# A change to a kernel

A Trainium2 kernel in Tile for eight cores. Each change is traced through the code before it is run; then its result is given, and at the end why.

## The inputs

From the reference program:

~~~python
kernel_name = 'mk_conv_seq_d2_conv_nchw512_r4_6c5825'
~~~

The reference program's inputs, by name, type and shape, before any split over the cores:

~~~text
x: bfloat16 [32, 128, 32, 32]
L0_conv_gn_w: bfloat16 [128]
L0_conv_gn_b: bfloat16 [128]
L0_conv_qkv_w: bfloat16 [384, 128]
L0_conv_qkv_b: bfloat16 [384]
L0_conv_proj_w: bfloat16 [128, 128]
L0_conv_proj_b: bfloat16 [128]
L1_conv_Wq: bfloat16 [16, 128]
L1_conv_bq: bfloat16 [16]
L1_conv_Wk: bfloat16 [16, 128]
L1_conv_bk: bfloat16 [16]
L1_conv_Wv: bfloat16 [128, 128]
L1_conv_bv: bfloat16 [128]
L1_conv_gamma: bfloat16 [1]
~~~

## The kernel

This version passes the check below.

~~~python
from concourse import mybir
import concourse.bass as bass
from concourse.masks import make_identity
BF = mybir.dt.bfloat16
F32 = mybir.dt.float32
FR = mybir.dt.float32r
ACTF = mybir.ActivationFunctionType
OP = mybir.AluOpType
AX = mybir.AxisListType
NB = 4
N = 1024
C = 128
HN = 512
SCALE = float(C) ** -0.5
def input_shard_spec():
    return {"x": (("core_a", "core_b", "hbm"), None, None, None)}
def col(ap):
    return ap.unsqueeze(1)
def merge(*gens):
    state = [[g, n, 0] for g, n in gens]
    while state:
        state.sort(key=lambda s: (s[2] + 1) / s[1])
        s = state[0]
        try:
            next(s[0])
            s[2] += 1
        except StopIteration:
            state.remove(s)
def kernel(tc, ins, outs):
    nc = tc.nc
    ins = {k: v[tuple(slice(None) for _ in v.shape)] for k, v in ins.items()}
    out = outs[0][:, :, :, :]
    x_in = ins["x"].rearrange("b c h w -> c b (h w)")
    out_v = out.rearrange("(r b) c h w -> b c r (h w)", r=8)
    from contextlib import ExitStack
    with ExitStack() as es:
        cst = es.enter_context(tc.sbuf_pool(name="cst", bufs=1))
        wk = es.enter_context(tc.sbuf_pool(name="wk", bufs=2))
        pp = es.enter_context(tc.sbuf_pool(name="pp", bufs=3))
        big = es.enter_context(tc.psum_pool(name="big", bufs=3))
        sml = es.enter_context(tc.psum_pool(name="sml", bufs=2))
        xs = []
        for b in range(NB):
            t = cst.tile([C, N], BF, name=f"x{b}")
            xs.append(t)
        nc.sync.dma_start(out=xs[0][:], in_=x_in[:, 0, :])
        w3 = cst.tile([C, 3, C], BF, name="w3")
        nc.scalar.dma_start(out=w3[:], in_=ins["L0_conv_qkv_w"].rearrange("(t p) c -> p t c", p=C))
        pw = cst.tile([C, C], BF, name="pw")
        nc.sync.dma_start(out=pw[:], in_=ins["L0_conv_proj_w"])
        vecs = cst.tile([C, 8], BF, name="vecs")
        nc.scalar.dma_start(out=vecs[:, 0:1], in_=col(ins["L0_conv_gn_w"]))
        nc.scalar.dma_start(out=vecs[:, 1:2], in_=col(ins["L0_conv_gn_b"]))
        nc.scalar.dma_start(out=vecs[:, 2:5], in_=ins["L0_conv_qkv_b"].rearrange("(t p) -> p t", p=C))
        nc.gpsimd.dma_start(out=vecs[:, 5:6], in_=col(ins["L0_conv_proj_b"]))
        nc.gpsimd.dma_start(out=vecs[:, 6:7], in_=col(ins["L1_conv_bv"]))
        nc.gpsimd.dma_start(out=vecs[:, 7:8], in_=ins["L1_conv_gamma"].unsqueeze(1).to_broadcast([C, 1]))
        wqk = cst.tile([16, 2, C], BF, name="wqk")
        nc.sync.dma_start(out=wqk[:, 0, :], in_=ins["L1_conv_Wq"])
        nc.sync.dma_start(out=wqk[:, 1, :], in_=ins["L1_conv_Wk"])
        wv1 = cst.tile([C, C], BF, name="wv1")
        nc.sync.dma_start(out=wv1[:], in_=ins["L1_conv_Wv"])
        for b in range(1, NB):
            nc.sync.dma_start(out=xs[b][:], in_=x_in[:, b, :])
        bqk = cst.tile([C, 2], BF, name="bqk")
        nc.gpsimd.memset(bqk[:], 0.0)
        for i, nm in enumerate(("L1_conv_bq", "L1_conv_bk")):
            for j in range(4):
                nc.gpsimd.dma_start(out=bqk[32 * j + 1:32 * j + 17, i:i + 1], in_=col(ins[nm]))
        ident = cst.tile([C, C], BF, name="ident")
        make_identity(nc, ident[:])
        g4 = cst.tile([C, 32, 4], F32, name="g4")
        nc.gpsimd.memset(g4[:], 0.25)
        nc.gpsimd.affine_select(out=g4[:], in_=g4[:], compare_op=OP.is_ge, fill=0.0, base=0,
                                pattern=[[-4, 32], [0, 4]], channel_multiplier=1)
        nc.gpsimd.affine_select(out=g4[:], in_=g4[:], compare_op=OP.is_ge, fill=0.0, base=3,
                                pattern=[[4, 32], [0, 4]], channel_multiplier=-1)
        sel = cst.tile([C, 4, 32], BF, name="sel")
        nc.gpsimd.memset(sel[:], 0.0)
        nc.gpsimd.memset(sel[:, :, 0:1], 1.0)
        vf = cst.tile([C, 8], F32, name="vf")
        nc.vector.tensor_copy(vf[:], vecs[:])
        bqkf = cst.tile([C, 2], F32, name="bqkf")
        nc.vector.tensor_copy(bqkf[:], bqk[:])
        for j in range(4):
            nc.vector.memset(bqkf[32 * j:32 * j + 1, 1:2], 1.0)
        mhalf = cst.tile([C, NB], F32, name="mhalf")
        nc.gpsimd.memset(mhalf[:], -0.5)
        hs = [None] * NB
        def gnorm(lo, hi):
            k = hi - lo
            ms = wk.tile([C, NB, 2], F32, name="ms")
            for b in range(lo, hi):
                st = wk.tile([C, 2, 6], F32, name="st")
                for i in range(2):
                    nc.vector.bn_stats(st[:, i, :], xs[b][:, i * HN:(i + 1) * HN])
                nc.vector.bn_aggr(ms[:, b - lo, :], st[:])
            sq = wk.tile([C, NB], F32, name="sq")
            nc.vector.tensor_mul(sq[:, :k], ms[:, :k, 0], ms[:, :k, 0])
            nc.vector.tensor_add(ms[:, :k, 1], ms[:, :k, 1], sq[:, :k])
            gp = sml.tile([C, 512], F32, name="sm")
            nc.tensor.matmul(gp[:, 0:2 * k], g4[:].rearrange("p a b -> p (a b)"),
                             ms[:, :k, :].rearrange("p a b -> p (a b)"), start=True, stop=True)
            gm = wk.tile([C, NB, 2], F32, name="gm")
            nc.vector.tensor_copy(gm[:, :k, :], gp[:, 0:2 * k].rearrange("p (a b) -> p a b", b=2))
            ve = wk.tile([C, NB], F32, name="ve")
            nc.vector.tensor_mul(sq[:, :k], gm[:, :k, 0], gm[:, :k, 0])
            nc.vector.scalar_tensor_tensor(ve[:, :k], gm[:, :k, 1], 1e-5, sq[:, :k], OP.add, OP.subtract)
            rs = wk.tile([C, NB], F32, name="rs")
            nc.gpsimd.tensor_tensor(rs[:, :k], ve[:, :k], mhalf[:, :k], OP.pow)
            aa = wk.tile([C, NB], F32, name="aa")
            bb = wk.tile([C, NB], F32, name="bb")
            nc.vector.tensor_scalar(aa[:, :k], rs[:, :k], vf[:, 0:1], None, OP.mult)
            nc.vector.tensor_mul(bb[:, :k], gm[:, :k, 0], aa[:, :k])
            nc.vector.tensor_scalar(bb[:, :k], bb[:, :k], -1.0, vf[:, 1:2], OP.mult, OP.add)
            for b in range(lo, hi):
                h = cst.tile([C, N], BF, name=f"h{b}")
                nc.vector.tensor_scalar(h[:], xs[b][:], aa[:, b - lo:b - lo + 1], bb[:, b - lo:b - lo + 1], OP.mult, OP.add)
                hs[b] = h
        gnorm(0, 1)
        p0 = sml.tile([C, 512], F32, name="sm")
        nc.tensor.matmul(p0[:, 0:128], w3[:, 0, :], w3[:, 1, :], start=True, stop=True)
        nc.tensor.matmul(p0[:, 128:129], w3[:, 1, :], vecs[:, 2:3], start=True, stop=True)
        a0 = cst.tile([C, C], BF, name="a0")
        nc.vector.tensor_scalar(a0[:], p0[:, 0:128], SCALE, None, OP.mult)
        u0 = cst.tile([C, 1], F32, name="u0")
        nc.vector.tensor_scalar(u0[:], p0[:, 128:129], SCALE, None, OP.mult)
        pT = sml.tile([C, 512], BF, name="sm")
        nc.tensor.transpose(pT[:, 0:128], pw[:], ident[:])
        nc.tensor.transpose(pT[:, 128:256], wv1[:], ident[:])
        nc.tensor.transpose(pT[:, 256:272], wqk[:, 0, :], ident[0:16, 0:16])
        nc.tensor.transpose(pT[:, 272:288], wqk[:, 1, :], ident[0:16, 0:16])
        pwT = cst.tile([C, C], BF, name="pwT")
        nc.vector.tensor_copy(pwT[:], pT[:, 0:128])
        wv1T = cst.tile([C, C], FR, name="wv1T")
        nc.vector.tensor_scalar(wv1T[:], pT[:, 128:256], vf[:, 7:8], None, OP.mult)
        wq4 = cst.tile([C, 4, 32], FR, name="wq4")
        wk4 = cst.tile([C, 4, 32], FR, name="wk4")
        zer = cst.tile([C, C], F32, name="zer")
        nc.gpsimd.memset(zer[:], 0.0)
        for w4, o in ((wq4, 256), (wk4, 272)):
            nc.vector.tensor_copy(w4[:].rearrange("p a b -> p (a b)"), zer[:])
            nc.vector.tensor_copy(w4[:, :, 1:17], pT[:, o:o + 16].unsqueeze(1).to_broadcast([C, 4, 16]))
        p1 = sml.tile([C, 512], F32, name="sm")
        nc.tensor.matmul(p1[:, 0:128], w3[:, 2, :], pwT[:], start=True, stop=True)
        nc.tensor.matmul(p1[:, 128:129], pwT[:], vecs[:, 4:5], start=True, stop=True)
        w2 = cst.tile([C, C], BF, name="w2")
        nc.vector.tensor_copy(w2[:], p1[:, 0:128])
        pbv = cst.tile([C, 1], F32, name="pbv")
        nc.vector.tensor_add(pbv[:], p1[:, 128:129], vf[:, 5:6])
        gbv = cst.tile([C, 1], F32, name="gbv")
        nc.vector.tensor_mul(gbv[:], vf[:, 6:7], vf[:, 7:8])
        vts = [cst.tile([C, 8, C + 1], BF, name=f"vt{i}") for i in range(4)]
        for t in vts:
            nc.gpsimd.memset(t[:, :, C:C + 1], 1.0)
        x1s = [None] * NB
        q4s = [None] * NB
        k4s = [None] * NB
        negs = [None] * NB
        fins = [cst.tile([C, N], BF, name=f"fin{b}") for b in range(NB)]
        evr = cst.tile([C, NB, 8, N], BF, name="every")
        lsum = cst.tile([C, NB, 8], F32, name="lsum")
        def values(lhs, rhs, vt):
            for g in range(2):
                pv = sml.tile([C, 4, C], F32, name="sm")
                for i in range(4):
                    m = g * 4 + i
                    nc.tensor.matmul(pv[:, i, :], lhs[:, m * C:(m + 1) * C], rhs[:], start=True, stop=True)
                nc.vector.tensor_copy(vt[:, g * 4:(g + 1) * 4, 0:C], pv[:])
                yield
        def attend(lhsf, rhsf, vt, resid, bias, dst, lsl):
            for hh in range(2):
                ps = []
                for p in range(4):
                    sp = big.tile([C, 2, HN], F32, name="bg")
                    for i in range(2):
                        m = 2 * p + i
                        nc.tensor.matmul(sp[:, i, :], lhsf(m), rhsf(m, hh), start=True, stop=True)
                    pt = pp.tile([C, 2, HN], BF, name=f"P{p}")
                    nc.scalar.activation(pt[:], sp[:], ACTF.Exp)
                    ps.append(pt)
                    yield
                tr = sml.tile([C, 4, C], BF, name="sm")
                o = wk.tile([C, 4, C], BF, name="o")
                for j2 in range(2):
                    av = sml.tile([C, 2, C + 1], F32, name="sm")
                    for jj in range(2):
                        j = 2 * j2 + jj
                        for m in range(8):
                            nc.tensor.matmul(av[:, jj, :], ps[m // 2][:, m % 2, j * C:(j + 1) * C], vt[:, m, :],
                                             start=m == 0, stop=m == 7)
                    rl = wk.tile([C, 2], F32, name="rl")
                    nc.vector.reciprocal(rl[:], av[:, :, C])
                    nc.vector.tensor_tensor(o[:, 2 * j2:2 * j2 + 2, :], av[:, :, 0:C],
                                            rl[:].unsqueeze(2).to_broadcast([C, 2, C]), OP.mult)
                    if lsl is not None:
                        nc.vector.tensor_copy(lsl[:, hh * 4 + 2 * j2:hh * 4 + 2 * j2 + 2], av[:, :, C])
                    yield
                for j in range(4):
                    nc.tensor.transpose(tr[:, j, :], o[:, j, :], ident[:])
                nc.vector.scalar_tensor_tensor(dst[:, hh * HN:(hh + 1) * HN], resid[:, hh * HN:(hh + 1) * HN], bias[:],
                                               tr[:].rearrange("p a b -> p (a b)"), OP.add, OP.add)
                yield
        def layer0(b):
            h = hs[b]
            t = wk.tile([C, N], BF, name="t")
            for hh in range(2):
                pt = sml.tile([C, HN], F32, name="sm")
                nc.tensor.matmul(pt[:], a0[:], h[:, hh * HN:(hh + 1) * HN], start=True, stop=True)
                nc.scalar.activation(t[:, hh * HN:(hh + 1) * HN], pt[:], ACTF.Identity, bias=u0[:])
            yield
            vt = vts[b % 2]
            yield from values(h, w2, vt)
            x1 = wk.tile([C, N], FR, name="x1", bufs=3)
            x1s[b] = x1
            yield from attend(lambda m: h[:, m * C:(m + 1) * C], lambda m, hh: t[:, hh * HN:(hh + 1) * HN],
                              vt, xs[b], pbv, x1, lsum[:, b, :])
        def rowmax(b):
            x1 = x1s[b]
            vt = vts[2 + b % 2]
            q4 = wk.tile([C, N], FR, name="q4")
            k4 = wk.tile([C, N], FR, name="k4")
            for hh in range(2):
                for w4, dst, i in ((wq4, q4, 0), (wk4, k4, 1)):
                    pq = sml.tile([C, HN], F32, name="sm")
                    nc.tensor.matmul(pq[:], w4[:].rearrange("p a b -> p (a b)"), x1[:, hh * HN:(hh + 1) * HN],
                                     start=True, stop=True)
                    nc.scalar.activation(dst[:, hh * HN:(hh + 1) * HN], pq[:], ACTF.Identity, bias=bqkf[:, i:i + 1])
                yield
            nm = wk.tile([C, 8], F32, name="nm")
            q4b = wk.tile([C, N], FR, name="q4b")
            dg = wk.tile([C, 8, C], BF, name="dg")
            for j in range(8):
                sp = big.tile([C, 2, HN], F32, name="bg")
                for i in range(2):
                    g = 32 * (2 * (j % 2) + i)
                    nc.tensor.matmul(sp[:, i, :], q4[g:g + 32, j * C:(j + 1) * C], k4[g:g + 32, i * HN:(i + 1) * HN],
                                     start=True, stop=True)
                nc.vector.tensor_reduce(nm[:, j:j + 1], sp[:], AX.XY, OP.max, negate=True)
                nc.vector.tensor_scalar(dg[:, j, :], ident[:], nm[:, j:j + 1], None, OP.mult)
                if j % 4 == 3:
                    hh = j // 4
                    pr = sml.tile([C, HN], F32, name="sm")
                    nc.tensor.matmul(pr[:], sel[:].rearrange("p a b -> p (a b)"),
                                     dg[:, hh * 4:hh * 4 + 4, :].rearrange("p a b -> p (a b)"), start=True, stop=True)
                    sl = slice(hh * HN, (hh + 1) * HN)
                    nc.vector.tensor_tensor(q4b[:, sl], q4[:, sl].bitcast(F32), pr[:], OP.add)
                yield
            yield from values(x1, wv1T, vt)
            q4s[b], k4s[b] = q4b, k4
        def layer1(b):
            q4b, k4 = q4s[b], k4s[b]
            def lf(m):
                g = 32 * (m % 4)
                return k4[g:g + 32, m * C:(m + 1) * C]
            def rf(m, hh):
                g = 32 * (m % 4)
                return q4b[g:g + 32, hh * HN:(hh + 1) * HN]
            yield from attend(lf, rf, vts[2 + b % 2], x1s[b][:].bitcast(F32), gbv, fins[b], None)
            with tc.collective(replica_groups=[list(range(8))], shared_outs=[evr[:, b, :, :]], sems=1) as cc:
                (recv,) = cc.sems
                inc = cc.remote_dma_broadcast_einops(evr[:, b, :, :], fins[b][:], remote_sem=recv, repeat="R p f -> S p R f")
                cc.wait_inc(recv, inc, acquire=[evr[:, b, :, :]])
            nc.sync.dma_start(out=out_v[b], in_=evr[:, b, :, :])
            yield
        U0, UM, U1 = 17, 12, 15
        merge((layer0(0), U0))
        gnorm(1, NB)
        merge((layer0(1), U0), (rowmax(0), UM))
        merge((layer0(2), U0), (rowmax(1), UM), (layer1(0), U1))
        merge((layer0(3), U0), (rowmax(2), UM), (layer1(1), U1))
        merge((rowmax(3), UM), (layer1(2), U1))
        merge((layer1(3), U1))
~~~

## The check

Each version is built for the chip and then run in the instruction-level simulator with its race detector on. The run must end, and the outputs must be finite and agree with the reference within bounds. A version can fail by a data race, a semaphore race, a deadlock, NaN or inf, wrong values, a read of memory that it has not written, or a refusal by the build. The simulator fills memory that was never written with NaN and refuses most reads of bytes that still belong to an earlier tile. Tile gives a tile its slot at its first write; tiles of one tag take their slots in the order in which the code first writes them, while other ready work may be reordered; a deadlock over slots is found when the kernel is built.

## Change 1, to the kernel above

~~~diff
--- before.py
+++ after.py
@@ -36,9 +36,10 @@
     with ExitStack() as es:
         cst = es.enter_context(tc.sbuf_pool(name="cst", bufs=1))
         wk = es.enter_context(tc.sbuf_pool(name="wk", bufs=2))
-        pp = es.enter_context(tc.sbuf_pool(name="pp", bufs=3))
+        pp = es.enter_context(tc.sbuf_pool(name="pp", bufs=2))
         big = es.enter_context(tc.psum_pool(name="big", bufs=3))
-        sml = es.enter_context(tc.psum_pool(name="sml", bufs=2))
+        mxp = es.enter_context(tc.psum_pool(name="mxp", bufs=1))
+        sml = es.enter_context(tc.psum_pool(name="sml", bufs=3))
         xs = []
         for b in range(NB):
             t = cst.tile([C, N], BF, name=f"x{b}")
@@ -115,7 +116,7 @@
             nc.vector.tensor_scalar(bb[:, :k], bb[:, :k], -1.0, vf[:, 1:2], OP.mult, OP.add)
             for b in range(lo, hi):
                 h = cst.tile([C, N], BF, name=f"h{b}")
-                nc.vector.tensor_scalar(h[:], xs[b][:], aa[:, b - lo:b - lo + 1], bb[:, b - lo:b - lo + 1], OP.mult, OP.add)
+                (nc.vector if b == 0 else nc.gpsimd).tensor_scalar(h[:], xs[b][:], aa[:, b - lo:b - lo + 1], bb[:, b - lo:b - lo + 1], OP.mult, OP.add)
                 hs[b] = h
         gnorm(0, 1)
         p0 = sml.tile([C, 512], F32, name="sm")
@@ -154,120 +155,212 @@
         for t in vts:
             nc.gpsimd.memset(t[:, :, C:C + 1], 1.0)
         x1s = [None] * NB
-        q4s = [None] * NB
-        k4s = [None] * NB
-        negs = [None] * NB
         fins = [cst.tile([C, N], BF, name=f"fin{b}") for b in range(NB)]
         evr = cst.tile([C, NB, 8, N], BF, name="every")
-        lsum = cst.tile([C, NB, 8], F32, name="lsum")
-        def values(lhs, rhs, vt):
-            for g in range(2):
-                pv = sml.tile([C, 4, C], F32, name="sm")
-                for i in range(4):
-                    m = g * 4 + i
-                    nc.tensor.matmul(pv[:, i, :], lhs[:, m * C:(m + 1) * C], rhs[:], start=True, stop=True)
-                nc.vector.tensor_copy(vt[:, g * 4:(g + 1) * 4, 0:C], pv[:])
-                yield
-        def attend(lhsf, rhsf, vt, resid, bias, dst, lsl):
-            for hh in range(2):
-                ps = []
-                for p in range(4):
-                    sp = big.tile([C, 2, HN], F32, name="bg")
-                    for i in range(2):
-                        m = 2 * p + i
-                        nc.tensor.matmul(sp[:, i, :], lhsf(m), rhsf(m, hh), start=True, stop=True)
-                    pt = pp.tile([C, 2, HN], BF, name=f"P{p}")
-                    nc.scalar.activation(pt[:], sp[:], ACTF.Exp)
-                    ps.append(pt)
-                    yield
+        rls = cst.tile([C, 2, NB, 8], F32, name="rls")
+        wq4f = wq4[:].rearrange("p a b -> p (a b)")
+        wk4f = wk4[:].rearrange("p a b -> p (a b)")
+        self_ = sel[:].rearrange("p a b -> p (a b)")
+        def values(lhs, rhs, vt, g, eng):
+            pv = sml.tile([C, 4, C], F32, name="sm")
+            for i in range(4):
+                m = g * 4 + i
+                nc.tensor.matmul(pv[:, i, :], lhs[:, m * C:(m + 1) * C], rhs[:], start=True, stop=True)
+            if eng is nc.scalar:
+                nc.scalar.copy(vt[:, g * 4:(g + 1) * 4, 0:C], pv[:])
+            else:
+                eng.tensor_copy(vt[:, g * 4:(g + 1) * 4, 0:C], pv[:])
+        class Attend:
+            def __init__(self, tag, b, lhsf, rhsf, vt, resid, bias, dst, rl):
+                self.tag, self.b, self.lhsf, self.rhsf, self.vt = tag, b, lhsf, rhsf, vt
+                self.resid, self.bias, self.dst, self.rl = resid, bias, dst, rl
+                self.ps = {}
+                self.o = {}
+            def scores(self, k):
+                hh, p = divmod(k, 4)
+                pt = pp.tile([C, 2, HN], BF, name=f"P{self.tag}{p}")
+                sps = []
+                for i in range(2):
+                    m = 2 * p + i
+                    sp = big.tile([C, HN], F32, name="bg")
+                    nc.tensor.matmul(sp[:], self.lhsf(m), self.rhsf(m, hh), start=True, stop=True)
+                    sps.append(sp)
+                for i in range(2):
+                    nc.scalar.activation(pt[:, i, :], sps[i][:], ACTF.Exp)
+                self.ps[hh, p] = pt
+            def av(self, q, part):
+                hh, j2 = divmod(q, 2)
+                if part == 0:
+                    self.avt = sml.tile([C, 2, C + 1], F32, name="sm")
+                j = 2 * j2 + part
+                for m in range(8):
+                    nc.tensor.matmul(self.avt[:, part, :], self.ps[hh, m // 2][:, m % 2, j * C:(j + 1) * C],
+                                     self.vt[:, m, :], start=m == 0, stop=m == 7)
+                if part == 1:
+                    if j2 == 0:
+                        self.o[hh] = wk.tile([C, 4, C], BF, name=f"o{self.tag}")
+                    rl = self.rl[:, 2 * q:2 * q + 2]
+                    nc.vector.reciprocal(rl, self.avt[:, :, C])
+                    nc.vector.tensor_tensor(self.o[hh][:, 2 * j2:2 * j2 + 2, :], self.avt[:, :, 0:C],
+                                            rl.unsqueeze(2).to_broadcast([C, 2, C]), OP.mult)
+            def back(self, hh):
                 tr = sml.tile([C, 4, C], BF, name="sm")
-                o = wk.tile([C, 4, C], BF, name="o")
-                for j2 in range(2):
-                    av = sml.tile([C, 2, C + 1], F32, name="sm")
-                    for jj in range(2):
-                        j = 2 * j2 + jj
-                        for m in range(8):
-                            nc.tensor.matmul(av[:, jj, :], ps[m // 2][:, m % 2, j * C:(j + 1) * C], vt[:, m, :],
-                                             start=m == 0, stop=m == 7)
-                    rl = wk.tile([C, 2], F32, name="rl")
-                    nc.vector.reciprocal(rl[:], av[:, :, C])
-                    nc.vector.tensor_tensor(o[:, 2 * j2:2 * j2 + 2, :], av[:, :, 0:C],
-                                            rl[:].unsqueeze(2).to_broadcast([C, 2, C]), OP.mult)
-                    if lsl is not None:
-                        nc.vector.tensor_copy(lsl[:, hh * 4 + 2 * j2:hh * 4 + 2 * j2 + 2], av[:, :, C])
-                    yield
                 for j in range(4):
-                    nc.tensor.transpose(tr[:, j, :], o[:, j, :], ident[:])
-                nc.vector.scalar_tensor_tensor(dst[:, hh * HN:(hh + 1) * HN], resid[:, hh * HN:(hh + 1) * HN], bias[:],
+                    nc.tensor.transpose(tr[:, j, :], self.o[hh][:, j, :], ident[:])
+                sl = slice(hh * HN, (hh + 1) * HN)
+                nc.vector.scalar_tensor_tensor(self.dst[:, sl], self.resid[:, sl], self.bias[:],
                                                tr[:].rearrange("p a b -> p (a b)"), OP.add, OP.add)
-                yield
-        def layer0(b):
-            h = hs[b]
-            t = wk.tile([C, N], BF, name="t")
-            for hh in range(2):
-                pt = sml.tile([C, HN], F32, name="sm")
-                nc.tensor.matmul(pt[:], a0[:], h[:, hh * HN:(hh + 1) * HN], start=True, stop=True)
-                nc.scalar.activation(t[:, hh * HN:(hh + 1) * HN], pt[:], ACTF.Identity, bias=u0[:])
-            yield
-            vt = vts[b % 2]
-            yield from values(h, w2, vt)
-            x1 = wk.tile([C, N], FR, name="x1", bufs=3)
-            x1s[b] = x1
-            yield from attend(lambda m: h[:, m * C:(m + 1) * C], lambda m, hh: t[:, hh * HN:(hh + 1) * HN],
-                              vt, xs[b], pbv, x1, lsum[:, b, :])
-        def rowmax(b):
-            x1 = x1s[b]
-            vt = vts[2 + b % 2]
-            q4 = wk.tile([C, N], FR, name="q4")
-            k4 = wk.tile([C, N], FR, name="k4")
-            for hh in range(2):
-                for w4, dst, i in ((wq4, q4, 0), (wk4, k4, 1)):
+        class Max:
+            def __init__(self, b):
+                self.b, self.x1, self.vt = b, x1s[b], vts[2 + b % 2]
+                self.q4 = wk.tile([C, N], FR, name="q4")
+                self.k4 = wk.tile([C, N], FR, name="k4")
+                self.nm = wk.tile([C, 8], F32, name="nm")
+                self.q4b = wk.tile([C, N], FR, name="q4b")
+                self.dg = wk.tile([C, 8, C], BF, name="dg")
+            def qk(self, hh):
+                sl = slice(hh * HN, (hh + 1) * HN)
+                for w4, dst, i in ((wk4f, self.k4, 1), (wq4f, self.q4, 0)):
                     pq = sml.tile([C, HN], F32, name="sm")
-                    nc.tensor.matmul(pq[:], w4[:].rearrange("p a b -> p (a b)"), x1[:, hh * HN:(hh + 1) * HN],
-                                     start=True, stop=True)
-                    nc.scalar.activation(dst[:, hh * HN:(hh + 1) * HN], pq[:], ACTF.Identity, bias=bqkf[:, i:i + 1])
-                yield
-            nm = wk.tile([C, 8], F32, name="nm")
-            q4b = wk.tile([C, N], FR, name="q4b")
-            dg = wk.tile([C, 8, C], BF, name="dg")
-            for j in range(8):
-                sp = big.tile([C, 2, HN], F32, name="bg")
+                    nc.tensor.matmul(pq[:], w4, self.x1[:, sl], start=True, stop=True)
+                    nc.scalar.activation(dst[:, sl], pq[:], ACTF.Identity, bias=bqkf[:, i:i + 1])
+            def smax(self, j):
+                sp = mxp.tile([C, 2, HN], F32, name="mx")
                 for i in range(2):
                     g = 32 * (2 * (j % 2) + i)
-                    nc.tensor.matmul(sp[:, i, :], q4[g:g + 32, j * C:(j + 1) * C], k4[g:g + 32, i * HN:(i + 1) * HN],
-                                     start=True, stop=True)
-                nc.vector.tensor_reduce(nm[:, j:j + 1], sp[:], AX.XY, OP.max, negate=True)
-                nc.vector.tensor_scalar(dg[:, j, :], ident[:], nm[:, j:j + 1], None, OP.mult)
-                if j % 4 == 3:
-                    hh = j // 4
-                    pr = sml.tile([C, HN], F32, name="sm")
-                    nc.tensor.matmul(pr[:], sel[:].rearrange("p a b -> p (a b)"),
-                                     dg[:, hh * 4:hh * 4 + 4, :].rearrange("p a b -> p (a b)"), start=True, stop=True)
-                    sl = slice(hh * HN, (hh + 1) * HN)
-                    nc.vector.tensor_tensor(q4b[:, sl], q4[:, sl].bitcast(F32), pr[:], OP.add)
-                yield
-            yield from values(x1, wv1T, vt)
-            q4s[b], k4s[b] = q4b, k4
-        def layer1(b):
-            q4b, k4 = q4s[b], k4s[b]
-            def lf(m):
+                    nc.tensor.matmul(sp[:, i, :], self.q4[g:g + 32, j * C:(j + 1) * C],
+                                     self.k4[g:g + 32, i * HN:(i + 1) * HN], start=True, stop=True)
+                nc.vector.tensor_reduce(self.nm[:, j:j + 1], sp[:], AX.XY, OP.max, negate=True)
+                nc.gpsimd.tensor_scalar(self.dg[:, j, :], ident[:], self.nm[:, j:j + 1], None, OP.mult)
+            def sel(self, hh):
+                pr = sml.tile([C, HN], F32, name="sm")
+                nc.tensor.matmul(pr[:], self_, self.dg[:, hh * 4:hh * 4 + 4, :].rearrange("p a b -> p (a b)"),
+                                 start=True, stop=True)
+                sl = slice(hh * HN, (hh + 1) * HN)
+                nc.vector.tensor_tensor(self.q4b[:, sl], self.q4[:, sl].bitcast(F32), pr[:], OP.add)
+            def lf(self, m):
                 g = 32 * (m % 4)
-                return k4[g:g + 32, m * C:(m + 1) * C]
-            def rf(m, hh):
+                return self.k4[g:g + 32, m * C:(m + 1) * C]
+            def rf(self, m, hh):
                 g = 32 * (m % 4)
-                return q4b[g:g + 32, hh * HN:(hh + 1) * HN]
-            yield from attend(lf, rf, vts[2 + b % 2], x1s[b][:].bitcast(F32), gbv, fins[b], None)
+                return self.q4b[g:g + 32, hh * HN:(hh + 1) * HN]
+        def make_t(b, hh, t):
+            pt = sml.tile([C, HN], F32, name="sm")
+            nc.tensor.matmul(pt[:], a0[:], hs[b][:, hh * HN:(hh + 1) * HN], start=True, stop=True)
+            nc.scalar.activation(t[:, hh * HN:(hh + 1) * HN], pt[:], ACTF.Identity, bias=u0[:])
+        def send(b):
             with tc.collective(replica_groups=[list(range(8))], shared_outs=[evr[:, b, :, :]], sems=1) as cc:
                 (recv,) = cc.sems
                 inc = cc.remote_dma_broadcast_einops(evr[:, b, :, :], fins[b][:], remote_sem=recv, repeat="R p f -> S p R f")
                 cc.wait_inc(recv, inc, acquire=[evr[:, b, :, :]])
             nc.sync.dma_start(out=out_v[b], in_=evr[:, b, :, :])
-            yield
-        U0, UM, U1 = 17, 12, 15
-        merge((layer0(0), U0))
-        gnorm(1, NB)
-        merge((layer0(1), U0), (rowmax(0), UM))
-        merge((layer0(2), U0), (rowmax(1), UM), (layer1(0), U1))
-        merge((layer0(3), U0), (rowmax(2), UM), (layer1(1), U1))
-        merge((rowmax(3), UM), (layer1(2), U1))
-        merge((layer1(3), U1))
+        done = {}
+        step = [0]
+        def ready(u, lag=1):
+            return u in done and done[u] + lag <= step[0]
+        att0, att1, mx = {}, {}, {}
+        def prep(b):
+            t = wk.tile([C, N], BF, name="t")
+            x1s[b] = wk.tile([C, N], FR, name="x1", bufs=3)
+            h = hs[b]
+            att0[b] = Attend("a", b, lambda m: h[:, m * C:(m + 1) * C], lambda m, hh: t[:, hh * HN:(hh + 1) * HN],
+                             vts[b % 2], xs[b], pbv, x1s[b], rls[:, 0, b, :])
+            return t
+        ts = {0: prep(0)}
+        with tc.manual_schedule(engines={mybir.EngineType.PE, mybir.EngineType.Activation, mybir.EngineType.DVE}):
+            for hh in range(2):
+                make_t(0, hh, ts[0])
+                done["T", 0, hh] = -5
+            for g in range(2):
+                values(hs[0], w2, vts[0], g, nc.vector)
+                done["V", 0, g] = -5
+            gn_done = False
+            kl, ke = 0, 0
+            avq, todo = [], []
+            for b in range(NB):
+                if b:
+                    todo += [("T", b, 0), ("T", b, 1), ("V", b, 0), ("V", b, 1)]
+            def can(u):
+                k, b, i = u
+                if k in ("T", "V"):
+                    return kl >= 8 * (b - 1) + 4 and gn_done
+                if k == "B0":
+                    return ready(("A0", b, 2 * i + 1))
+                if k == "B1":
+                    return ready(("A1", b, 2 * i + 1))
+                if k == "QK":
+                    return ready(("B0", b, i))
+                if k == "W":
+                    return ready(("B0", b, i))
+                if k == "SM":
+                    return ready(("QK", b, 1)) and (i == 0 or ("SM", b, i - 1) in done)
+                if k == "SEL":
+                    return ready(("SM", b, 4 * i + 3))
+            def run(u):
+                k, b, i = u
+                done[u] = step[0]
+                if k == "T":
+                    if i == 0:
+                        ts[b] = prep(b)
+                    make_t(b, i, ts[b])
+                elif k == "V":
+                    values(hs[b], w2, vts[b % 2], i, nc.vector)
+                elif k == "B0":
+                    att0[b].back(i)
+                elif k == "B1":
+                    att1[b].back(i)
+                    if i == 1:
+                        send(b)
+                elif k == "QK":
+                    if i == 0:
+                        mx[b] = Max(b)
+                    mx[b].qk(i)
+                elif k == "W":
+                    values(x1s[b], wv1T, vts[2 + b % 2], i, nc.vector)
+                elif k == "SEL":
+                    mx[b].sel(i)
+            todo += [(k, b, i) for b in range(NB) for k in ("B0", "QK", "W", "SEL", "B1") for i in range(2)]
+            sms = [("SM", b, i) for b in range(NB) for i in range(8)]
+            while todo or avq or kl < 8 * NB or ke < 8 * NB:
+                if kl < 8 * NB and ready(("T", kl // 8, 1), 0):
+                    b = kl // 8
+                    att0[b].scores(kl % 8)
+                    kl += 1
+                    if kl % 4 == 0:
+                        hh = (kl // 4 + 1) % 2
+                        avq += [(step[0], "A0", b, 2 * hh), (step[0], "A0", b, 2 * hh + 1)]
+                if not gn_done and kl >= 2:
+                    gnorm(1, NB)
+                    gn_done = True
+                avs = []
+                if avq and avq[0][0] < step[0]:
+                    avs.append(avq.pop(0)[1:])
+                def av(u, part):
+                    (att0 if u[0] == "A0" else att1)[u[1]].av(u[2], part)
+                for u in avs:
+                    av(u, 0)
+                if sms and can(sms[0]):
+                    u = sms.pop(0)
+                    mx[u[1]].smax(u[2])
+                    done[u] = step[0]
+                if ke < 8 * NB and ready(("SEL", ke // 8, (ke % 8) // 4)):
+                    b = ke // 8
+                    if ke % 8 == 0:
+                        att1[b] = Attend("b", b, mx[b].lf, mx[b].rf, vts[2 + b % 2], x1s[b][:].bitcast(F32), gbv,
+                                         fins[b], rls[:, 1, b, :])
+                    att1[b].scores(ke % 8)
+                    ke += 1
+                    if ke % 4 == 0:
+                        hh = (ke // 4 + 1) % 2
+                        avq += [(step[0], "A1", b, 2 * hh), (step[0], "A1", b, 2 * hh + 1)]
+                for u in avs:
+                    av(u, 1)
+                    done[u] = step[0]
+                n = 0
+                for u in list(todo):
+                    if n < 3 and can(u):
+                        run(u)
+                        todo.remove(u)
+                        n += 1
+                step[0] += 1
+                assert step[0] < 1000
~~~

### Trace

1. The diff, hunk by hunk.
 - Pools: `pp` goes to 2 buffers, new PSUM pool `mxp` gets 1, `sml` goes to 3.
 - `gnorm`: `h` for b>0 is computed on GpSimd.
 - The generators become `values`, `Attend`, `Max`, `make_t` and `send`; `big` tiles shrink to `[C, HN]`; the P tags become `Pa0..3` and `Pb0..3`; `o` becomes `oa`/`ob`; reciprocals go to `rls`; the `dg` multiply moves to GpSimd.
 - A step loop under `tc.manual_schedule` for PE, Activation and DVE replaces `merge`. It uses `done`, `todo`, `avq`, `sms`, `kl` and `ke`.

2. PSUM space. `big` is 3 tiles of 2 KiB, so 3 banks. `mx` is 4 KiB, so 2 banks. `sm` is 3 banks (`[C,2,129]` F32 is 1032 bytes). The total is 8 of 8, which fits. SBUF: `pp` grows from 24 to 32 KiB and the total stays below 208 KiB.

3. Operand legality. `nc.gpsimd.tensor_scalar` on `h` reads SBUF `xs`, `aa` and `bb`; the `dg` one reads `ident` and `nm`. The Trainium skill's PSUM page says GpSimd cannot touch PSUM, and none of these operands is there. The PE row group in `smax` takes `q4[g:g+32]` and `k4[g:g+32]` at the same partitions, as before. This closes.

4. Two row tiles into one bank? In `smax`, i=0 writes `sp[:,0,:]` and i=1 writes `sp[:,1,:]`, which are separate 2 KiB banks. In `scores` each m has its own `big` tile. This closes.

5. Names. Method `sel` in `Max` does not hide tensor `sel`, and `self_` is built before the class. `prep` binds `t` and `h` per call. `rls` is written by `reciprocal` before it is read. All bytes have a writer.

6. `avt` spans parts 0 and 1. Between them the code issues only `smax` (tag `mx`) and `scores` (tag `bg`), so no `sm` tile intervenes. This closes.

7. P slots, 2 per tag. `Pa0` is written at k=0, 4 and 8; the third write needs the A0 q=0,1 reads of the first. The push at step 3 is popped at steps 4 and 5; k=8 issues at step 8. This closes for layer 0.

8. Tags with 2 slots in `Max`: `q4`, `k4`, `q4b`, `nm` and `dg`, plus the shared `vts[2 + b % 2]`. Does `QK` or `W` of b=2 come after layer 1 of b=0 has finished reading? `can("QK")` and `can("W")` test only `ready(("B0", b, i))`. Nothing there names layer 1, so the loop is run by hand.
 - Steps 0–3: `kl` goes 1, 2, 3, 4; `gnorm(1, NB)` runs at step 1. At step 3 A0(0,0) and A0(0,1) are queued, and T(1,0), T(1,1), V(1,0) run.
 - Steps 4–7: A0(0,0) at 4 with V(1,1); A0(0,1) at 5; B0(0,0) at 6; at 7 `kl`=8, with QK(0,0) and W(0,0).
 - Steps 8–12: A0(0,2) at 8, A0(0,3) at 9, B0(0,1) at 10. At 11 `kl`=12 and T(2,0), T(2,1), V(2,0) use up the limit `n < 3`. At 12: V(2,1), QK(0,1), W(0,1).
 - SM(0,0..7) runs at steps 13 to 20, one a step.
 - A0(1,0), A0(1,1) at 12 and 13; B0(1,0) at 14; QK(1,0) at 15, the second `k4` tile; A0(1,2), A0(1,3) at 16 and 17; B0(1,1) at 18; T/V of b=3 take step 19; QK(1,1) at 20.
 - SEL(0,0) at 17, so `ke` becomes 1 at 18, 2 at 19, 3 at 20, 4 at 21. SEL(0,1) at 21, so `ke` is 5 at 22, 6 at 23, 7 at 24 and 8 at 25.
 - `kl`=20 at step 19 queues A0(2,0), A0(2,1); they pop at 20 and 21; B0(2,0) runs at 22; QK(2,0) and W(2,0) run at 23.

9. What step 23 does. QK(2,0) makes the third `Max`, and its first write is `nc.scalar.activation(dst[:, sl], ...)` with `dst` = `self.k4`. Tag `k4` has 2 slots, held by Max(0) and Max(1). The slot of Max(0) is free only after its last reader, `self.lf(m)` in `att1[0].scores(6)` and `scores(7)`, issued at steps 24 and 25. So the Activation instruction of step 23 waits for PE matmuls of steps 24 and 25.

10. Can PE reach those matmuls while Activation stands still? Activation is under the manual schedule, and the skill's PSUM page says the ScalarE queue is strict FIFO, so every later Exp stands behind this write. PE at step 24 first does `att0[3].scores(0)` with `kl` going to 25: two `big` tiles. Then `att1[0].scores(6)` needs two more. With 3 slots, its second tile needs an Exp of step 24, which sits behind the blocked activation. PE therefore stops before m=5, 6 and 7 of layer 1, b=0. The cycle is closed: `k4`(2) → PE scores(6,7) of b=0 → Exp on Activation → the `k4`(2) write.

11. The other resource at the same step: W(2,0) overwrites `vts[2]`, columns m=0..3, at step 23. A1(0,2) and A1(0,3) read `vts[2]` after `ke`=8 at step 25. `vts` are fixed tiles, so these reads follow the write in code order and would take the values of b=2. That would give wrong numbers if the kernel could be built and ended.

12. `x1` with 3 slots: the write by B0(3,0) follows A0(3,1), near step 30, while B1(0,1) needs A1(0,3), at about step 28. This is close and matters little beside step 9.

13. Weighing. PSUM space, operand legality and P slots close. Two faults stand: the `k4` slot cycle at step 23, fixed by program order on every schedule, and the overwritten `vts[2]`. The slot cycle is found when the kernel is built, so it is met before any value is compared. The forecast is a deadlock; if the manual order did not bind, the outcome would be wrong values.

Verdict before the run: it deadlocks (chance of passing: 4 in 100).

### Result

The version deadlocked.

~~~text
concourse.bass_interp.DeadlockException: Deadlock detected!
Tile k4_951 (needed by I-957, InstActivation from kernel.py::226) is waiting for a slot of tag 'k4' (without tag= or offset=, a tile's tag is its name) of pool 'wk' (bufs=2); all of that tag's slots are held by k4_419, k4_629.
Tile bg_991 (needed by I-992, InstMatmult from kernel.py::186) is waiting for a slot of tag 'bg' (without tag= or offset=, a tile's tag is its name) of pool 'big' (bufs=3); all of that tag's slots are held by bg_968, bg_970, bg_989.
If the tiles on a line above must be live at the same time, raise bufs= for their tag or give some of them another tag.
Core 0, ins I-960, InstActivation from kernel.py::226 deadlocked waiting for instruction I-957, InstActivation from kernel.py::226 to start in instruction I-960
Core 0, ins I-972, InstActivation from kernel.py::189 deadlocked waiting for instruction I-960, InstActivation from kernel.py::226 to start in instruction I-972
Core 0, ins I-973, InstActivation from kernel.py::189 deadlocked waiting for instruction I-972, InstActivation from kernel.py::189 to start in instruction I-973
Core 0, ins I-993, InstActivation from kernel.py::189 deadlocked waiting for instruction I-973, InstActivation from kernel.py::189 to start in instruction I-993
Core 0, ins I-994, InstActivation from kernel.py::189 deadlocked waiting for instruction I-992, InstMatmult from kernel.py::186 to complete in instruction I-994
Core 0, ins I-995, InstMatmult from kernel.py::197 deadlocked waiting for instruction I-992, InstMatmult from kernel.py::186 to start in instruction I-995
Core 0, ins I-996, InstMatmult from kernel.py::197 deadlocked waiting for instruction I-995, InstMatmult from kernel.py::197 to start in instruction I-996
Core 0, ins I-997, InstMatmult from kernel.py::197 deadlocked waiting for instruction I-996, InstMatmult from kernel.py::197 to start in instruction I-997
[cut]
~~~

## Trying a fix

Steps 8 to 10 found it: k4_951 is the k4 of Max(2), k4_419 and k4_629 those of Max(0) and Max(1), and bg_991 is a layer 1 score tile. QK has to wait for the last layer 1 scores of b-2, and W, by step 11, for its last A1.

~~~diff
--- before.py
+++ after.py
@@ -290,7 +290,7 @@
                     return ready(("A1", b, 2 * i + 1))
                 if k == "QK":
-                    return ready(("B0", b, i))
+                    return ready(("B0", b, i)) and ke >= 8 * (b - 1)
                 if k == "W":
-                    return ready(("B0", b, i))
+                    return ready(("B0", b, i)) and (b < 2 or ready(("A1", b - 2, 3), 0))
                 if k == "SM":
                     return ready(("QK", b, 1)) and (i == 0 or ("SM", b, i - 1) in done)
~~~

QK(2,0) moves to step 25, after `ke` reaches 8; W(2,0) moves to 27, after A1(0,3). For b=3 they fall at 33 and 35. B1(0,1) at 28 still precedes B0(3,0) at 30, so the three `x1` slots suffice, and P slots recycle in order. No space is added. The conditions wait only on work that proceeds without them. What remains is a hidden fault in GpSimd work or the collectives under the manual schedule. Chance of passing: 84 in 100.

The patched version passed the check.

The run confirms that the patched version builds, ends and agrees with the reference; it was not run on a chip. The patch cures the fault. It gives up part of the lookahead: by hand count QK(2,0) moves from step 23 to 25 and W(2,0) to 27. The W condition was not run alone, so it is not proven. `B0` of b=3 still reuses an `x1` slot with no test for B1(0,1), and is safe only by the count.

## Why change 1 failed

The deciding rule is a slot rule plus code order, from the code and the message: under `tc.manual_schedule` a write that needs a reused slot must not come, on its in-order engine, ahead of work that the old tile's last reader still waits for. In the original kernel `layer1(0)` is finished in the `merge` before the one that holds `rowmax(2)`, which protected both `k4` and `vts[2]`.

On a chip. The build stops while the instructions are being ordered, so no program exists and nothing reaches a chip.

The trace in hindsight. No. 8, 9 and 10 are the deciding steps, and they hold. The result settles step 13's doubt whether the manual order binds: it does. Step 13's words "on every schedule" are false: the cycle needs the Exps of step 24 to stay behind the blocked `k4` write on Activation, which the manual order fixes. Without it, ready Exps could be ordered ahead of that write.

Step 11's second fault was never met by a run, because the build stopped first. By code order A1(0,2) and A1(0,3) fall in steps 26 and 27, after W(2,0) in step 23. The patched version puts W(2,0) after them by its own condition. Step 12's `x1` margin is left as it was: by hand count B1(0,1) at 28 and B0(3,0) at 30.

To carry over. When a hand-written issue order under `tc.manual_schedule` lets a batch start early, compare for each tag the step of the write that needs a reused slot with the step of the old tile's last reader on every in-order engine. Check also whether the write holds back work that this reader needs. For a fixed tile that is reused, no slot wait protects the old data: the order of the code alone decides what a reader gets.
